# A change to a kernel

A Trainium2 kernel in raw Bass. Each change is traced through the code before it is run; then its result is given, and at the end why.

## The kernel

This version passes the check below. Parts that the changes do not touch are left out, as marked.

~~~python
import concourse.bass as bass
from concourse import mybir
from contextlib import ExitStack
F32 = mybir.dt.float32
I32 = mybir.dt.int32
F16 = mybir.dt.float16
BF16 = mybir.dt.bfloat16
ALU = mybir.AluOpType
ACT = mybir.ActivationFunctionType
AX = mybir.AxisListType
P = 128
N = 6250
D = 256
DC = D // P
NT = -(-N // P)
# ... lines 16 to 18 left out
R, H0, HD0 = 8, 8, 32
H1, HD1 = 4, 64
E0, F0 = 32, 64
E1, F1 = 8, 1024
EPS = 1e-5
W0 = D + H0
G = 2
GE = G * P
GROUPS0 = (E + NT * (GE - 1)) // GE + 1
SG = 4
STEPS0 = -(-GROUPS0 // SG)
ST = SG * G
WK = P // H0
WS0 = WK // SG
WIN0 = -(-STEPS0 // WS0)
STEPS = WIN0 * WS0
# ... lines 35 to 41 stand in the diff
NOWHERE = float(1 << 20)
BITS = 64
assert BITS ** SG <= 1 << 24 and NT <= BITS
assert STEPS % RING == 0 and WS0 == 4 and GROUPS0 <= STEPS0 * SG <= GT and GC * P >= GT
class Chain:
    def __init__(self, eng, sem):
        self.eng, self.sem, self.n = eng, sem, 0
    def link(self, ins):
        ins.then_inc(self.sem, 1)
        self.n = self.n + 1
        self.eng.wait_ge(self.sem, self.n)
class Count:
    def __init__(self, stage, name, ahead):
        self.sem, self.ahead = stage.sem(name), ahead
    def start(self, eng):
        eng.sem_inc(self.sem, self.ahead)
# ... lines 58 to 61 left out
class Landed:
    def __init__(self, stage, name, slots, dmas=1):
        self.sems, self.step = [stage.sem(f"{name}{u}") for u in range(slots)], 16 * dmas
    def start(self, eng):
        for sem in self.sems:
            eng.sem_inc(sem, self.step)
    def slot(self, eng, i, u):
        eng.wait_ge(self.sems[u], (i + 1) * self.step)
    def all(self, eng, n):
        for u, sem in enumerate(self.sems):
            eng.wait_ge(sem, ((n - u + len(self.sems) - 1) // len(self.sems) + 1) * self.step)
class Stage:
    def __init__(self, nc, name):
        self.nc, self.name, self.ctx, self.sems = nc, name, ExitStack(), []
# ... lines 76 to 82 left out
    def sb(self, name, shape, dt=F32, side="left"):
        return self.ctx.enter_context(self.nc.sbuf_tensor(f"{self.name}_{name}", shape, dt, side=side))
    def banks(self, n=8):
        return [self.ctx.enter_context(self.nc.psum_tensor(f"{self.name}_bank{i}", [P, 512], F32)) for i in range(n)]
    def sem(self, name):
        self.sems.append(self.nc.alloc_semaphore(f"{self.name}_{name}"))
        return self.sems[-1]
    def block(self):
        return self.ctx.enter_context(self.nc.Block())
def col(ap, start, size=1):
    out = ap[:, start:start + size] if isinstance(start, int) else ap[:, bass.ds(start, size)]
    if size == 1 and len(ap.shape) > 2:
        names = " ".join("abcd"[: len(ap.shape) - 2])
        out = out.rearrange(f"p o {names} -> p (o {names})")
    return out
def flat(ap):
    names = " ".join("abcd"[: len(ap.shape) - 1])
    return ap.rearrange(f"p {names} -> p ({names})")
def rows(ap, start, size):
    return ap[start:start + size, :] if isinstance(start, int) else ap[bass.ds(start, size), :]
def tiles(eng, n, unroll, body, base=0):
# ... lines 104 to 123 left out
    def __init__(self, nc, s, k, banks, known=None, work=None):
        self.nc, self.k, self.banks = nc, k, banks
        self.mean, self.rstd = known or (s.sb("mean", [P, NT]), s.sb("rstd", [P, NT]))
        self.tmp, self.var, self.sd = (s.sb(n, [P, NT]) for n in ("tmp", "var", "sd"))
        self.xn = s.sb("xn", [P, 2, D]) if work is None else work[:, 0:2, :]
        self.dve = s.sem("dve")
        self.var_ok, self.sd_ok = s.sem("var_ready"), s.sem("sd_ready")
        self.xn_ok = Count(s, "xn_ready", 2)
        self.t_ps = Count(s, "xnT_in_psum", 2)
        self.t_ok = Count(s, "xnT_ready", 2)
# ... lines 134 to 139 left out
        ch.n = ch.n + t1 - t0
# ... lines 141 to 196 left out
def registers(nc, eng, ap, top):
    return nc.values_load_multi_w_load_instructions(ap, engines=(eng,), min_val=0, max_val=top,
                                                    skip_runtime_bounds_check_because="the tables are built on the chip, within the bound")[1]
def relation_rows(nc, a, k):
    with Stage(nc, "rows") as s:
        bank = s.banks()
# ... lines 203 to 209 left out
        HW, CW = R * W0, R * W0 + R * H0
        PW = 2 * (-(-CW // 10))
        pieces = [(o, min(o + PW, CW)) for o in range(0, CW, PW)]
        NP = len(pieces)
        assert NP == 5 and pieces[-1][0] < HW and PW <= 512
        wcat = [s.sb(f"w_{n}", [P, DC, CW], F16) for n in ("high", "low")]
        xh = [s.sb(f"xnT_{n}", [P, 2, D], F16) for n in ("high", "low")]
        hb = s.sb("h_rows", [P, 2, R, W0])
        ends_i, ends_f = s.sb("line_end_i", [1, 2, 2 * GE], I32), s.sb("row_zero", [1, GE])
        e_row, e_type = (s.sb(n, [EP, EL], I32) for n in ("edge_rows", "edge_type"))
        first, junk = s.sb("first_dst", [NT, NF], I32), s.sb("junk", [P, NF])
        lim, pos, pos_i = s.sb("limit", [NT, 2]), s.sb("position", [NT, 2]), s.sb("position_i", [NT, 2], I32)
        win = s.sb("window", [NT, 2, GE], I32)
# ... lines 223 to 234 left out
        one, link, nxt = (s.sb(n, [WIN0, WK]) for n in ("one", "link", "next"))
        gate = s.sb("gates", [WIN0, 4, H0, K18])
        cleared, iotas, consts = s.sem("cleared"), s.sem("iotas"), s.sem("consts")
        loaded = [s.sem(f"x_loaded{j}") for j in range(4)]
        weights = [s.sem(f"weights_loaded{j}") for j in range(2)]
# ... lines 240 to 247 left out
        node_ok, node_st, turn_ok, turn_ps, turn_free = (s.sem(n) for n in ("nodes_ready", "nodes_stored", "arrays_ready", "arrays_in_psum", "arrays_kept"))
# ... lines 249 to 253 left out
        h_ps, h_ok = Count(s, "h_in_psum", NP), Count(s, "h_kept", NP)
        def w_turned(n, r):
            return (wcat[n][:, :, r * W0:r * W0 + D], bank[2 + r % 4][:, :].rearrange("p (c o) -> p c o", c=DC))
        def v_turned(n, i):
            c, j = divmod(i, 2)
            to = wcat[n][:, c, HW:CW].rearrange("p (r h) -> p r h", r=R) if j else wcat[n][:, c, 0:HW].rearrange("p (r w) -> p r w", r=R)[:, :, D:W0]
# ... lines 260 to 262 left out
        def vectors(eng, j, name):
            eng.wait_ge(cleared, 1)
            with nc.allow_non_contiguous_dma(reason="attention vectors, one word a lane"):
                for h in range(H0):
                    p0 = h * HD0 % P
                    eng.dma_start(ablk[p0:p0 + HD0, h * HD0 // P, j * H0 + h:j * H0 + h + 1],
                                  a[name][h:h + 1, :].rearrange("a b -> b a")).then_inc(attn_in, 16)
        @block.gpsimd
# ... lines 271 to 277 stand in the diff
            nc.gpsimd.iota(col_i[:, :], [[0, 1]], base=0, channel_multiplier=1).then_inc(iotas, 1)
            nc.gpsimd.memset(mask[:, :, :, :], 0.0).then_inc(cleared, 1)
            nc.gpsimd.memset(gate[:, :, :, :], 0.0).then_inc(cleared, 1)
            pool.wait_ge(line_st, 16 * 4)
            pool.wait_ge(pos_ok, 1)
            for j in range(2):
                nc.gpsimd.indirect_dma_start(win[:, j, :], None, k.dst_s.rearrange("(e o) -> e o", o=1),
                                             bass.IndirectOffsetOnAxis(pos_i[:, j:j + 1], 0)).then_inc(wins, 16)
# ... lines 286 to 636 left out
def attend0(nc, a, k):
    with Stage(nc, "sum") as s:
        bank = s.banks()
        pick_b, side_b, w_b, sum_b = bank[0:2], bank[2], bank[3], bank[4:8]
        DVE, PE = mybir.EngineType.DVE, mybir.EngineType.PE
        ring = s.sb("ring", [P, RING * ST, W0])
# ... lines 643 to 648 left out
        low, raw, seg, diff, ex = (s.sb(n, [P, GE]) for n in ("low", "raw", "segment_max", "under_max", "exp"))
        mask, gate = s.sb("masks", [P, 2, 3, MW]), s.sb("gates", [1, 2, 4, H0, K18])
        ends = s.sb("ends", [1, 2, H0, K18])
        S = H0 * K18 + 2
        links = s.sb("links", [1, 2 * S])
        carry, carry_c = s.sb("carry", [1, 2, WK, H0]), s.sb("carry_col", [P, 2])
        top, drop, fade = (s.sb(n, [1, H0]) for n in ("top", "drop", "fade"))
        gain = s.sb("gain", [P, H0])
        zero = s.sb("zero", [P, XW])
        forward, back = links[:, 0:H0 * K18], links[:, S - 2:S - 2 + H0 * K18]
# ... lines 659 to 664 stand in the diff
        off_ok, far_ok, turned, picked, rel_ok, kept_ok, part_ok, scored = (s.sem(n) for n in (
# ... lines 666 to 670 left out
        low_ok, top_ok, drop_ok, fade_ok, less_ok, gain_ps, gain_ok, faded = (s.sem(n) for n in (
            "low_ready", "top_ready", "drop_ready", "fade_ready", "fade_less_one", "gain_in_psum", "gain_ready", "faded"))
        minus_ok, zero_ok, zeroed, cleared = s.sem("minus_col_ready"), s.sem("zero_ready"), s.sem("zeroed"), s.sem("cleared")
        block = s.block()
        @block.gpsimd
        def _(pool):
# ... lines 677 to 684 left out
        def _(sp):
# ... lines 686 to 705 left out
        def _(act):
            act.wait_ge(minus_ok, 1)
            def turn(n):
# ... lines 709 to 725 left out
            def window(w):
                act.wait_ge(drop_ok, w + 1)
                nc.scalar.activation(fade[:, :], drop[:, :], ACT.Exp).then_inc(fade_ok, 1)
                act.wait_ge(diff_ok, w + 1)
                nc.scalar.activation(ex[:, :], diff[:, :], ACT.Exp).then_inc(exp_ok, 1)
                act.wait_ge(w_ps, w + 1)
                nc.scalar.activation(ring[:, w % 2 * WS0 * ST:(w % 2 + 1) * WS0 * ST, D:W0], w_b[:, 0:GE].rearrange("p (t h) -> p t h", h=H0), ACT.Copy).then_inc(w_ok, 1)
            turn(0)
            turn(1)
            for n in range(STEPS0 + LAG):
                if n + 2 < STEPS0:
# ... lines 737 to 744 stand in the diff
            nc.vector.memset(ends[:, :, :, :], 0.0)
            nc.vector.memset(links[:, :], 0.0)
            nc.vector.memset(score[:, :, :, :, :], 0.0)
            nc.vector.memset(k.acc[:, :, :], 0.0).then_inc(cleared, 1)
            v.wait_ge(cleared, 1)
            lane8 = k.iota[:, 0:R].rearrange("p (o r) -> p o r", o=1).broadcast_to([P, ST, R])
            spread = lambda t, n, w: t[:, n * ST:(n + 1) * ST].rearrange("p (t o) -> p t o", o=1).broadcast_to([P, ST, w])
            def relation(n):
                nc.vector.tensor_tensor(rel[:, n % 2, :, :], spread(k.type_f, n, R), lane8, ALU.is_equal).then_inc(rel_ok, 1)
# ... lines 754 to 758 left out
            def reduce(n):
                v.wait_ge(kept_ok, n + 1)
                nc.vector.reduce_sum(part[:, :, :], kept[:, :, :].rearrange("p t (r h) -> p t h r", r=R), AX.X).then_inc(part_ok, 1)
            def add_src(n):
                v.wait_ge(gathered[n % RING], (n // RING + 1) * ST * 16)
                v.wait_ge(part_ok, n + 1)
                o, z = n % WS0 * SG, n % RING * ST
                nc.vector.tensor_tensor(score[:, n // WS0 % 2, :, o:o + SG, :], part[:, :, :].rearrange("p (g j) h -> p j g h", j=G),
                                        ring[:, z:z + ST, D:W0].rearrange("p (g j) h -> p j g h", j=G), ALU.add).then_inc(scored, 1)
            def messages(m, half):
# ... lines 769 to 776 stand in the diff
                if g:
                    v.wait_ge(added, g)
                nc.vector.tensor_tensor(col(k.acc, b), sum_b[g % SG][:, 0:W0], col(k.acc, b), ALU.add).then_inc(added, 1)
            def leaky(w):
                v.wait_ge(score_ps, w + 1)
                nc.vector.tensor_scalar(low[:, :], side_b[:, 0:GE], 0.2, None, ALU.mult).then_inc(low_ok, 1)
                v.wait_ge(low_ok, w + 1)
                nc.vector.tensor_tensor(raw[:, :], side_b[:, 0:GE], low[:, :], ALU.max).then_inc(raw_ok, 1)
            def max_forward(w):
                v.wait_ge(tables_in[w % 2], (w // 2 + 1) * 32)
                v.wait_ge(raw_ok, w + 1)
                nc.vector.tensor_tensor_scan(seg[:, :], mask[:, w % 2, 0, 0:GE], raw[:, :], 0.0, ALU.mult, ALU.max).then_inc(seg_ok, 1)
            def max_backward(w):
                v.wait_ge(seg_ok, w * 2 + 1)
                nc.vector.tensor_tensor_scan(seg[:, ::-1], mask[:, w % 2, 0, GE:0:-1], seg[:, ::-1], 0.0, ALU.mult, ALU.max).then_inc(seg_ok, 1)
            def row_ends(w):
                v.wait_ge(ends_ps, w + 1)
                if w:
                    v.wait_ge(linked, w * 2)
                nc.vector.tensor_copy(ends[:, 0, :, 0:1], by_head(forward)[:, :, WK:WK + 1])
                nc.vector.tensor_copy(ends[:, :, :, 1:WK + 1], side_b[0:1, 0:2 * P].rearrange("o (j c h) -> o j h c", j=2, h=H0)).then_inc(ends_ok, 1)
            def link(w):
                v.wait_ge(ends_ok, w + 1)
                g, e = (t.rearrange("o j h c -> o j (h c)") for t in (gate[:, w % 2, 0:2], ends[:, :, :, :]))
                nc.vector.tensor_tensor_scan(forward, g[:, 0, :], e[:, 0, :], 0.0, ALU.mult, ALU.max).then_inc(linked, 1)
                nc.vector.tensor_tensor_scan(back[:, ::-1], g[:, 1, ::-1], e[:, 1, ::-1], 0.0, ALU.mult, ALU.max).then_inc(linked, 1)
            def carry_over(w):
                v.wait_ge(linked, w * 2 + 2)
                nc.vector.tensor_tensor(carry[:, :, :, :].rearrange("o j c h -> o j h c"), met, gate[:, w % 2, 2:4, :, 0:WK], ALU.mult).then_inc(carry_ok, 1)
            def new_top(w):
                v.wait_ge(carry_ok, w + 1)
                nc.vector.tensor_tensor(top[:, :], carry[:, 0, 0, :], by_head(back)[:, :, 1], ALU.max).then_inc(top_ok, 1)
                v.wait_ge(top_ok, w + 1)
                nc.vector.tensor_tensor(drop[:, :], carry[:, 0, 0, :], top[:, :], ALU.subtract).then_inc(drop_ok, 1)
            def carry_columns(w):
                v.wait_ge(carry_ps, w + 1)
                nc.vector.tensor_copy(carry_c[:, :], side_b[:, 2 * P:2 * P + 2]).then_inc(carry_c_ok, 1)
            def under_max(w):
                v.wait_ge(carry_c_ok, w + 1)
                for j in range(2):
                    nc.vector.scalar_tensor_tensor(seg[:, :], mask[:, w % 2, 1 + j, 0:GE], carry_c[:, j:j + 1], seg[:, :], ALU.mult, ALU.max).then_inc(max_ok, 1)
                    v.wait_ge(max_ok, w * 2 + j + 1)
                nc.vector.tensor_tensor(diff[:, :], raw[:, :], seg[:, :], ALU.subtract).then_inc(diff_ok, 1)
            def less_one(w):
                v.wait_ge(fade_ok, w + 1)
                nc.vector.tensor_scalar(fade[:, :], fade[:, :], -1.0, None, ALU.add).then_inc(less_ok, 1)
            def rescale(w, b):
                v.wait_ge(gain_ps, w + 1)
                if w:
                    v.wait_ge(added, w * WK)
                nc.vector.tensor_scalar(gain[:, :], side_b[:, GAIN:GAIN + H0], 1.0, None, ALU.add).then_inc(gain_ok, 1)
                v.wait_ge(gain_ok, w + 1)
                to = col(k.acc, b)
                nc.vector.tensor_tensor(to[:, D:W0], to[:, D:W0], gain[:, :], ALU.mult)
                rows_ = to[:, 0:D].rearrange("p (h d) -> p h d", h=H0)
                nc.vector.tensor_tensor(rows_, rows_, gain[:, :].rearrange("p (h o) -> p h o", o=1).broadcast_to([P, H0, HD0]), ALU.mult).then_inc(faded, 1)
# ... lines 833 to 887 stand in the diff
        def _(pe):
            def pick(n):
                b = unpacked(nc, PE, k.blocks[0:1, n:n + 1], BITS, SG, NT - 1)
# ... lines 891 to 896 left out
            def total(m, j):
# ... lines 898 to 902 left out
                for u in range(G):
                    t = j * G + u
                    last = nc.tensor.matmul(sum_b[j][:, 0:W0], hot[:, m % 3, t, :], ring[:, m % RING * ST + t, :], start=(u == 0), stop=(u == G - 1))
                last.then_inc(summed, 1)
            def turn_scores(w):
                pe.wait_ge(scored, min((w + 1) * WS0, STEPS0))
                for j in range(G):
                    last = nc.tensor.transpose(side_b[:, j * P:(j + 1) * P], score[:, w % 2, j, :, :].rearrange("p g h -> p (g h)"), k.ident[:, :])
                last.then_inc(score_ps, 1)
            def turn_ends(w):
                pe.wait_ge(seg_ok, w * 2 + 2)
                nc.tensor.transpose(side_b[0:1, 0:P], seg[:, GE - 1:GE], k.ident[:, :])
                nc.tensor.transpose(side_b[0:1, P:2 * P], seg[:, 0:1], k.ident[:, :]).then_inc(ends_ps, 1)
            def turn_carry(w):
                pe.wait_ge(carry_ok, w + 1)
                for j in range(2):
                    last = nc.tensor.transpose(side_b[:, 2 * P + j:2 * P + j + 1], carry[:, j, :, :].rearrange("o c h -> o (c h)"), k.ident[0:1, 0:1])
                last.then_inc(carry_ps, 1)
            def turn_weights(w):
                pe.wait_ge(exp_ok, w + 1)
                for j in range(G):
                    last = nc.tensor.transpose(w_b[:, 0:GE].rearrange("p (g j h) -> p j g h", j=G, h=H0)[:, j], ex[:, j * P:(j + 1) * P], k.ident[:, :])
                last.then_inc(w_ps, 1)
            def spread_fade(w, m):
                pe.wait_ge(less_ok, w + 1)
                pe.wait_ge(hot_ok, m + 1)
# ... lines 929 to 955 stand in the diff
    return [((word >> (width * j)) & (bits - 1)).with_bounds(min_val=0, max_val=top) for j in range(n)]
# ... lines 957 to 964 stand in the diff
        self.expert = s.sb("expert", [1, self.tiles], I32)
    def work_in(self, s, bank):
        experts, top, self.bank = self.K, self.top, bank
        K, T = experts, self.tiles
# ... lines 969 to 976 left out
        self.running = s.sb("running", [P, K, NT])
        self.count, self.start_row, self.count_i = s.sb("count", [P, K]), s.sb("start_row", [P, K]), s.sb("count_i", [P, K], I32)
# ... lines 979 to 988 left out
    def choose(self, v, ch, t0=0, t1=NT):
        nc, K, n = self.nc, self.K, t1 - t0
# ... lines 991 to 1004 left out
    def vector(self, v, ch):
        nc, K = self.nc, self.K
# ... lines 1007 to 1018 left out
        ch.link(nc.vector.tensor_copy(self.total[:, :, :], self.work[:, :, :].rearrange("p t e -> p e t")))
# ... lines 1020 to 1026 stand in the diff
        ch.link(nc.vector.tensor_tensor_scan(self.start_row[:, :], self.count[:, :], self.count[:, :], 0.0, ALU.add, ALU.bypass))
        ch.link(nc.vector.tensor_tensor(self.start_row[:, :], self.start_row[:, :], self.count[:, :], ALU.subtract))
# ... lines 1029 to 1038 left out
        T = self.tiles
# ... lines 1040 to 1055 left out
        self.lane, self.first = (s.sb(x, [P, n]) for x in ("lane_of", "tile_of"))
        self.place_i, self.iota16 = s.sb("place_i", [P, n], I32), s.sb("iota16", [P, P], BF16)
        self.low = s.sb("slot_lanes", [P, tiles])
# ... lines 1059 to 1065 left out
    def slots(self, v, ch):
# ... lines 1067 to 1078 left out
        T = self.slot_tiles
        for b, step in enumerate(self.steps):
# ... lines 1081 to 1090 left out
    def slot_codes(self, out):
        T = self.slot_tiles
# ... lines 1093 to 1095 left out
        for b, step in enumerate(self.steps):
# ... lines 1097 to 1101 left out
def moe0(nc, a, k):
    with Stage(nc, "moe0") as s:
        bank = s.banks()
        CH, AHEAD, XN = 7, 4, 8
# ... lines 1106 to 1108 left out
        route = Route(nc, s, k, E0, 1)
        route.work_in(s, bank)
        T = route.tiles
# ... lines 1112 to 1118 left out
        spare = flat(route.pick[0][:, :, :])[:, 0:4 * D].rearrange("p (u f) -> p u f", u=4)
# ... lines 1120 to 1124 left out
        w1, w2 = s.sb("w1", [P, DC, E0, F0]), s.sb("w2", [F0, E0, D])
        b1, b2 = s.sb("b1", [P, E0, F0]), s.sb("b2", [P, E0, D])
        x = b2[:, 0:AHEAD * CH, :].rearrange("p (n t) f -> p n t f", n=AHEAD)
        hid, hT = s.sb("hidden", [P, 4, P]), s.sb("hidden_T", [F0, 4, P])
        router, loaded, loaded_b, rw_ps, rw_ok = (s.sem(n) for n in ("router_loaded", "weights_loaded", "biases_loaded", "router_in_psum", "router_ready"))
        x_in = [s.sem(f"x_loaded{u}") for u in range(AHEAD)]
        dve, mean_ok, node_ok, stat_ok, var_ok, sd_ok = (s.sem(n) for n in ("dve", "mean_ready", "x_ready", "stats_ready", "var_ready", "sd_ready"))
# ... lines 1132 to 1136 left out
        x_ps = Count(s, "x_in_psum", 8)
        x_ok, h_ps, h_ok, ht_ps, ht_ok, y_ps, y_add, y_ok = (Count(s, n, 4) for n in (
            "xT_ready", "hidden_in_psum", "hidden_ready", "hidden_T_in_psum", "hidden_T_ready", "y_in_psum", "y_biased", "y_ready"))
# ... lines 1140 to 1301 left out
        def _(pe):
# ... lines 1303 to 1335 left out
            def turn(i, slot):
# ... lines 1337 to 1341 left out
            def four(n, i, half):
# ... lines 1343 to 1355 left out
                for u in range(4):
                    ht_ok.done(pe, n + u)
                    x_ok.done(pe, n + 4 + u)
                    nc.tensor.matmul(bank[2 * u + 1][:, 0:D], hT[:, u, :], col(w2, e[u]), start=True, stop=True).then_inc(y_ps.sem, 1)
            for u in range(4):
                turn(0, u)
            with pe.Fori(0, T // 8) as i:
                for half in range(2):
                    four(i * 8 + half * 4, i, half)
# ... lines 1365 to 1401 stand in the diff
        CH, SLOTS, SETS = 7, 8, 4
        CHUNKS, GROUPS = NT // CH, NT // 4
# ... lines 1404 to 1414 left out
        loaded, cleared, wt_ps, wt_ok, v_ps, v_ok = (s.sem(n) for n in ("weights_loaded", "cleared", "wT_in_psum", "wT_ready", "v_in_psum", "v_ready"))
        brought = [s.sem(f"expert_rows_gathered{u}") for u in range(SLOTS)]
        node_ok, stat_ok, var_ok, sd_ok, dve = (s.sem(n) for n in ("x_summed", "stats_ready", "var_ready", "sd_ready", "dve"))
# ... lines 1418 to 1426 left out
        route = k.route1
# ... lines 1428 to 1442 left out
        def _(pool):
# ... lines 1444 to 1451 left out
            for n in range(GROUPS + 1):
                if n >= SETS:
                    pool.wait_ge(used, n - SETS + 1)
                for u in range(size(n)):
                    t = n * 4 + u
                    nc.gpsimd.indirect_dma_start(got[:, n % SETS, u, :], None, k.g_tab, bass.IndirectOffsetOnAxis(k.dst_i[:, t:t + 1], 0)).then_inc(arrived[n % SETS], 16)
                    nc.gpsimd.indirect_dma_start(left[:, n % SETS, u, :], None, k.l_tab, bass.IndirectOffsetOnAxis(k.src_i[:, t:t + 1], 0)).then_inc(arrived[n % SETS], 16)
        @block.sync
        def _(sp):
            sp.dma_start(w[:, :, 0:D], a["L1_gnn_weight"].rearrange("(c p) o -> p c o", p=P)).then_inc(loaded, 16)
            sp.wait_ge(cleared, 1)
            with nc.allow_non_contiguous_dma(reason="short vectors onto partitions"):
                for j, name in enumerate(("L1_gnn_attn_r", "L1_gnn_attn_l")):
                    for h in range(H1):
                        p0 = h * HD1 % P
                        sp.dma_start(ablk[p0:p0 + HD1, h * HD1 // P, j * H1 + h:j * H1 + h + 1],
# ... lines 1468 to 1474 stand in the diff
                sp.dma_start(k.g_tab[t * P:(t + 1) * P, :], g[:, t % SLOTS, :]).then_inc(stored[t % SLOTS], 16)
                sp.dma_start(k.l_tab[t * P:(t + 1) * P, :], g[:, t % SLOTS, D + H1:W]).then_inc(stored[t % SLOTS], 16)
# ... lines 1477 to 1479 left out
            def save(n):
                sp.wait_ge(x_ok, n + 1)
                if n < GROUPS:
# ... lines 1483 to 1489 stand in the diff
            for c, (t0, t1) in enumerate(parts):
# ... lines 1491 to 1501 left out
        def _(act):
# ... lines 1503 to 1535 left out
                nc.scalar.activation(out1[:, t % RING2, 0:D], xn1[:, t % RING2, :], ACT.Identity, scale=rstd2[:, (c + 1) % 2, 1, i:i + 1], bias=off2[:, t:t + 1]).then_inc(row_ok, 1)
# ... lines 1537 to 1544 stand in the diff
            for c, (t0, t1) in enumerate(parts):
# ... lines 1546 to 1560 left out
        def _(v):
# ... lines 1562 to 1664 left out
            def inverses(q):
# ... lines 1666 to 1673 stand in the diff
                weigh(n)
# ... lines 1675 to 1680 left out
            for c, (t0, t1) in enumerate(parts):
                part, half = slice(t0, t1), min(t0 + 4, t1)
                first, second = 2 * c + 2, 2 * c + 3
# ... lines 1684 to 1784 left out
B1 = 2 * P
SPARE = 2 + route_tiles(E1, 2, B1) % 2
T1 = route_tiles(E1, 2, B1) + route_tiles(E1, 2, B1) % 2
MC = F1 // P
XS, WS, HS = 64.0, 256.0, 64.0
def experts1(nc, a, k):
    with Stage(nc, "moe1") as s:
        bank = s.banks()
        Q = MC // 2
        route, DVE, PE, SC = k.route1, mybir.EngineType.DVE, mybir.EngineType.PE, mybir.EngineType.Activation
        k.weights.rest(s)
        w1, w2 = k.weights.w1, k.weights.w2
        lg, lb, b1 = s.sb("gain_T", [P, DC, E1]), s.sb("shift_T", [P, DC, E1]), s.sb("b1_T", [P, E1, MC])
        rows8, rowsb = s.sb("gain_rows", [E1, 2, D]), s.sb("b1_rows", [E1 * MC, P])
        b2 = s.sb("b2", [P, E1, D])
# ... lines 1800 to 1816 stand in the diff
            sp.dma_start(rows8[:, 0, :], a["L1_ffn_ln_g"]).then_inc(small, 16)
# ... lines 1818 to 1825 stand in the diff
            sent.start(pool)
            def load(n):
# ... lines 1828 to 1830 left out
                for h in range(2):
                    nc.gpsimd.indirect_dma_start(xi[:, n % 2, h, :], None, k.xn1, bass.IndirectOffsetOnAxis(k.slot_row[:, 2 * n + h:2 * n + h + 1], 0)).then_inc(tile_in[n % 2], 16)
            def scatter(n):
# ... lines 1834 to 1837 left out
                for h in range(2):
                    nc.gpsimd.indirect_dma_start(a["out"], bass.IndirectOffsetOnAxis(k.slot_node[:, 2 * n + h:2 * n + h + 1], 0), y[:, n % 2, h, :], None,
                                                 bounds_check=N - 1, oob_is_err=False, compute_op=ALU.add).then_inc(summed, 16)
# ... lines 1841 to 1844 left out
            for n in range(T1 - 2, T1):
                scatter(n)
# ... lines 1847 to 1858 stand in the diff
                for h in range(2):
                    last = nc.scalar.activation(y[:, u, h, :], y[:, u, h, :], ACT.Copy, scale=share[:, u, h:h + 1])
                last.then_inc(scaled.sem, 1)
            def turn(t, u, e):
# ... lines 1863 to 1868 left out
            def gelu(t, u, e):
                for q in range(Q):
                    h_ps.done(act, Q * t + q)
                    hs_ok.slot(act, Q * t + q)
                    for m in range(2):
                        last = nc.scalar.activation(hg[:, q, m * B1:(m + 1) * B1], bank[q][:, m * B1:(m + 1) * B1], ACT.Gelu,
                                                    scale=1.0 / (XS * WS), bias=col(b1[:, :, 2 * q + m], e))
                    last.then_inc(hg_ok.sem, 1)
# ... lines 1877 to 1904 stand in the diff
                scaled.slot(v, t)
                for j, mine in enumerate((k.slot_first, k.slot_second)):
                    last = nc.vector.tensor_tensor(either[:, u, j, :], tags[:, u, :, j], col(mine, t * 2, 2), ALU.mult)
                last.then_inc(either_ok, 1)
                v.wait_ge(either_ok, t + 1)
                nc.vector.tensor_tensor(share[:, u, :], either[:, u, 0, :], either[:, u, 1, :], ALU.add).then_inc(node_ok.sem, 1)
# ... lines 1911 to 1921 left out
            def split_h(t, u):
                for q in range(Q):
# ... lines 1924 to 1926 left out
                    f, high, low = hg[:, q, :], *(flat(part[:, u, 2 * q:2 * q + 2, :]) for part in hh)
                    nc.vector.tensor_scalar(high, f, HS, None, ALU.mult).then_inc(hhi_ok.sem, 1)
                    hhi_ok.done(v, Q * t + q)
                    nc.vector.scalar_tensor_tensor(low, f, HS, high, ALU.mult, ALU.subtract).then_inc(hs_ok.sem, 1)
            def result(i, u, e):
                y_ps.done(v, i * 2 + u)
                nc.vector.scalar_tensor_tensor(y[:, u], bank[6 + u][:, :].rearrange("p (h f) -> p h f", h=2), 1.0 / (HS * WS),
# ... lines 1934 to 1960 stand in the diff
                xe_ok.slot(pe, i * 2 + u)
# ... lines 1962 to 1965 left out
                last.then_inc(x_ps.sem, 1)
            def up(t, u, e):
                xs_ok.done(pe, t)
                for q in range(Q):
# ... lines 1970 to 1975 left out
                    last.then_inc(h_ps.sem, 1)
            def down(t, u, e):
                y_ok.slot(pe, t)
                hs_ok.done(pe, Q * t + Q - 1)
# ... lines 1980 to 2000 stand in the diff
    k = Kept()
    k.row_s = nc.dram_tensor("row_line", [E + 2 * GE], I32).ap()
# ... lines 2003 to 2014 left out
    k.l_tab = nc.dram_tensor("l_tab", [NPAD, H1], F32).ap()
# ... lines 2016 to 2022 stand in the diff
            k.rows0 = n.sb("rows0", [P, NT], I32)
# ... lines 2024 to 2033 left out
            k.slot_row, k.slot_node = (late.sb(n, [P, 2 * (T1 + 2)], I32, "right") for n in ("rows", "nodes"))
            k.weights = Weights(nc, late, a)
            k.slot_first, k.slot_second = (late.sb(n, [P, 2 * (T1 + 2)], F32, "right") for n in ("first", "second"))
# ... lines 2037 to 2058 left out
~~~

## The check

Each version is built for the chip and then run in the instruction-level simulator with its race detector on. The run must end, and the outputs must be finite and agree with the reference within bounds. A version can fail by a data race, a semaphore race, a deadlock, NaN or inf, wrong values, a read of memory that it has not written, or a refusal by the build. The simulator fills memory that was never written with NaN and refuses most reads of bytes that still belong to an earlier tile.

## Change 1, to the kernel above

~~~diff
--- before.py
+++ after.py
@@ -35,7 +35,7 @@
 GT = WIN0 * WK
 GC = -(-(GT + 1) // P)
 RING = 8
-LAG = WS0 + 1
+LAG = WS0 + 2
 K18 = WK + 2
 MW = GE + 4
 XW = D + 2
@@ -271,7 +271,7 @@
         def _(pool):
             nc.gpsimd.memset(ablk[:, :, :], 0.0).then_inc(cleared, 1)
             nc.gpsimd.memset(k.x[:, NT - 1, :], 0.0).then_inc(cleared, 1)
-            nc.gpsimd.memset(ends_i[:, 0, :], 0).then_inc(cleared, 1)
+            nc.gpsimd.iota(ends_i[:, 0, :], [[N * R // (2 * GE), 2 * GE]], base=0, channel_multiplier=0).then_inc(cleared, 1)
             nc.gpsimd.memset(ends_i[:, 1, :], 1 << 20).then_inc(cleared, 1)
             nc.gpsimd.memset(ends_f[:, :], -2.0).then_inc(cleared, 1)
             nc.gpsimd.iota(iota_i[:, :], [[1, GE]], base=0, channel_multiplier=0).then_inc(iotas, 1)
@@ -659,6 +659,10 @@
         by_head = lambda t: t.rearrange("o (h c) -> o h c", c=K18)
         met = links[:, :].rearrange("o (j n) -> o j n", j=2)[:, :, 0:H0 * K18].rearrange("o j (h c) -> o j h c", c=K18)[:, :, :, 0:WK]
         GAIN = 2 * P + 8
+        turn_at = {min((w + 1) * WS0, STEPS0 + 1): w for w in range(WIN0)}
+        weigh_at = {n + 1: w for n, w in turn_at.items()}
+        fade_at = {w * WS0 + LAG: w for w in range(WIN0)}
+        assert all(n + 2 <= w * WS0 + LAG for n, w in turn_at.items())
         gathered = [s.sem(f"gathered{u}") for u in range(RING)]
         near_in = [s.sem(f"local_rows_loaded{u}") for u in range(2)]
         tables_in = [s.sem(f"window_tables_loaded{u}") for u in range(2)]
@@ -737,8 +741,8 @@
                     turn(n + 2)
                 if 0 <= n - LAG + 1 < STEPS0:
                     one_hot(n - LAG + 1)
-                if n % WS0 == 0 and 0 < n // WS0 <= WIN0:
-                    window(n // WS0 - 1)
+                if n in weigh_at:
+                    window(weigh_at[n])
         @block.vector
         def _(v):
             nc.vector.tensor_scalar(minus[:, :], k.col[:, :], -1.0, None, ALU.mult).then_inc(minus_ok, 1)
@@ -769,8 +773,7 @@
                 v.wait_ge(w_ok, m // WS0 + 1)
                 t0 = m % RING * ST + half * ST // 2
                 to = ring[:, t0:t0 + ST // 2, 0:D].rearrange("p t (h d) -> p t h d", h=H0)
-                o = (m % WS0 * ST + half * ST // 2) * H0
-                by = w_b[:, o:o + ST // 2 * H0].rearrange("p (t h o) -> p t h o", t=ST // 2, o=1).broadcast_to([P, ST // 2, H0, HD0])
+                by = ring[:, t0:t0 + ST // 2, D:W0].rearrange("p t (h o) -> p t h o", o=1).broadcast_to([P, ST // 2, H0, HD0])
                 nc.vector.tensor_tensor(to, to, by, ALU.mult).then_inc(msg_ok, 1)
             def add(g, b):
                 v.wait_ge(summed, g + 1)
@@ -833,55 +836,50 @@
                 v.wait_ge(faded, w + 1)
             new = None
             for n in range(STEPS0 + LAG + 1):
-                m, w = n - LAG, n // WS0 - 1
+                m = n - LAG
                 scoring, adding, late = n < STEPS0, 0 <= m < STEPS0, 0 < m <= STEPS0
-                turning, fading = n % WS0 == 0 and 0 <= w < WIN0, n % WS0 == 1 and 0 <= w < WIN0
+                turning, weighing, fading = n in turn_at, n in weigh_at, n in fade_at
                 old = new
                 new = unpacked(nc, DVE, k.blocks[0:1, m:m + 1], BITS, SG, NT - 1) if adding else None
-                opening = adding and m % WS0 > 0
                 if scoring:
                     relation(n)
-                if opening:
+                if weighing:
+                    carry_columns(weigh_at[n])
+                if adding:
                     messages(m, 0)
-                if opening and turning:
+                if weighing:
+                    under_max(weigh_at[n])
+                if turning and adding:
                     messages(m, 1)
-                if fading:
-                    less_one(w)
                 if turning:
-                    leaky(w)
-                if turning:
-                    max_forward(w)
+                    leaky(turn_at[n])
+                    max_forward(turn_at[n])
                 if late:
                     add(m * SG - 2, old[2])
                 if turning:
-                    max_backward(w)
+                    max_backward(turn_at[n])
                 if scoring:
                     keep(n)
                 if late:
                     add(m * SG - 1, old[3])
-                if adding and not opening:
-                    messages(m, 0)
-                if turning:
-                    row_ends(w)
                 if scoring:
                     reduce(n)
                 if turning:
-                    link(w)
-                    carry_over(w)
-                if adding and not (opening and turning):
+                    row_ends(turn_at[n])
+                    link(turn_at[n])
+                    carry_over(turn_at[n])
+                if adding and not turning:
                     messages(m, 1)
                 if turning:
-                    new_top(w)
+                    new_top(turn_at[n])
+                if weighing:
+                    less_one(weigh_at[n])
                 if fading:
-                    rescale(w, new[0])
+                    rescale(fade_at[n], new[0])
                 if adding:
                     add(m * SG, new[0])
-                if turning:
-                    carry_columns(w)
                 if scoring:
                     add_src(n)
-                if turning:
-                    under_max(w)
                 if adding:
                     add(m * SG + 1, new[1])
         @block.tensor
@@ -929,27 +927,26 @@
                 nc.tensor.matmul(side_b[:, GAIN:GAIN + H0], hot[0:1, m % 3, 0, :], fade[0:1, :], start=True, stop=True).then_inc(gain_ps, 1)
             pick(0)
             for n in range(STEPS0 + LAG):
-                m, w = n - LAG, n // WS0 - 1
+                m = n - LAG
                 adding = 0 <= m < STEPS0
-                turning, fading = n % WS0 == 0 and 0 <= w < WIN0, n % WS0 == 1 and 0 <= w < WIN0
-                if turning:
-                    turn_scores(w)
-                if fading:
-                    spread_fade(w, m)
-                if turning:
-                    turn_ends(w)
+                if n in turn_at:
+                    turn_scores(turn_at[n])
+                if n in fade_at:
+                    spread_fade(fade_at[n], m)
                 if adding:
                     total(m, 0)
                     total(m, 1)
                 if n + 1 < STEPS0:
                     pick(n + 1)
-                if turning:
-                    turn_carry(w)
+                if n in turn_at:
+                    turn_ends(turn_at[n])
+                if n in weigh_at:
+                    turn_weights(weigh_at[n])
                 if adding:
                     total(m, 2)
                     total(m, 3)
-                if turning:
-                    turn_weights(w)
+                if n in turn_at:
+                    turn_carry(turn_at[n])
 def unpacked(nc, eng, ap, bits, n, top):
     word = registers(nc, eng, ap, bits ** n - 1)[0]
     width = bits.bit_length() - 1
@@ -957,8 +954,8 @@
 def route_tiles(experts, top, step=P):
     return (N * top + experts * (step - 1)) // step
 class Route:
-    def __init__(self, nc, s, k, experts, top, spare=0, step=P):
-        self.nc, self.k, self.K, self.top = nc, k, experts, top
+    def __init__(self, nc, s, k, experts, top, spare=0, step=P, least=0):
+        self.nc, self.k, self.K, self.top, self.least = nc, k, experts, top, least
         self.step, self.shift = step, step.bit_length() - 1
         self.tiles = route_tiles(experts, top, step) + spare
         self.place = [s.sb(f"place{j}", [P, NT]) for j in range(top)]
@@ -1020,7 +1017,7 @@
         ch.link(nc.vector.memset(self.reset, 1.0))
         ch.link(nc.vector.memset(self.reset[:, :, 0:1], 0.0))
         ch.link(nc.vector.tensor_tensor_scan(flat(self.running[:, :, :]), flat(self.reset), flat(self.total[:, :, :]), 0.0, ALU.mult, ALU.add))
-        ch.link(nc.vector.tensor_scalar(self.count[:, :], self.running[:, :, NT - 1], float(self.step - 1), None, ALU.add))
+        ch.link(nc.vector.tensor_scalar(self.count[:, :], self.running[:, :, NT - 1], float(self.least), float(self.step - 1), ALU.max, ALU.add))
         ch.link(nc.vector.tensor_copy(self.count_i[:, :], self.count[:, :]))
         ch.link(nc.vector.tensor_scalar(self.count_i[:, :], self.count_i[:, :], self.shift, self.shift, ALU.arith_shift_right, ALU.logical_shift_left))
         ch.link(nc.vector.tensor_copy(self.count[:, :], self.count_i[:, :]))
@@ -1365,37 +1362,43 @@
 class Weights:
     def __init__(self, nc, s, a):
         self.nc, self.a = nc, a
-        self.w2 = [[s.sb(f"w2_{n}{m}", [P, E1 * D], F16, "right") for m in range(AHEAD)] for n in ("high", "low")]
+        self.early = s.sb("early", [P, EARLY, 2048], F32, "right")
         self.stage = s.sb("stage", [P, 3, 2048], F32, "right")
-        self.staged = [s.sem(f"staged{u}") for u in range(3)]
+        self.staged = [s.sem(f"staged{u}") for u in range(EARLY + 3)]
         self.high_ok, self.low_ok = s.sem("high_ready"), s.sem("low_ready")
     def rest(self, s):
         self.w1 = [s.sb(f"w1_{n}", [P, DC, E1 * F1], F16) for n in ("high", "low")]
-        for t, n in zip(self.w2, ("high", "low")):
-            t.extend(s.sb(f"w2_{n}{m}", [P, E1 * D], F16) for m in range(AHEAD, MC))
+        self.w2 = [s.sb(f"w2_{n}", [P, E1, MC * D], F16) for n in ("high", "low")]
+    def first(self, e):
+        return 2 * e - 1 if e else 0
+    def second(self, e):
+        return min(2 * e + 2, PIECES - 1)
+    def place(self, n):
+        return (self.early[:, n, :], n, 1) if n < EARLY else (self.stage[:, (n - EARLY) % 3, :], EARLY + (n - EARLY) % 3, (n - EARLY) // 3 + 1)
     def part(self, n):
-        staged = self.stage[:, n % 3, :]
-        if AHEAD <= n < AHEAD + E1:
-            e = n - AHEAD
+        staged = self.place(n)[0]
+        if n == 0 or n % 2 and n < PIECES - 1:
+            e = (n + 1) // 2
             return (lambda: [t[:, :, e * F1:(e + 1) * F1] for t in self.w1]), staged.rearrange("p (c h) -> p c h", c=DC), self.a["L1_ffn_W1"][e].rearrange("(c p) h -> p c h", p=P)
-        m = n if n < AHEAD else n - E1
-        return ((lambda: [t[m][:, :].rearrange("p (e d) -> p e d", e=E1) for t in self.w2]), staged.rearrange("p (e d) -> p e d", e=E1),
-                self.a["L1_ffn_W2"][:, m * P:(m + 1) * P, :].rearrange("e p d -> p e d"))
+        e = n // 2 - 1 if n < PIECES - 1 else E1 - 1
+        return ((lambda: [t[:, e, :].rearrange("p (m d) -> p m d", m=MC) for t in self.w2]), staged.rearrange("p (m d) -> p m d", m=MC),
+                self.a["L1_ffn_W2"][e].rearrange("(m p) d -> p m d", p=P))
     def load(self, sp, n):
-        if n >= 3:
+        if n >= EARLY + 3:
             sp.wait_ge(self.low_ok, n - 2)
         _, to, src = self.part(n)
-        sp.dma_start(to, src).then_inc(self.staged[n % 3], 16)
+        sp.dma_start(to, src).then_inc(self.staged[self.place(n)[1]], 16)
     def high(self, act, n):
         to, src, _ = self.part(n)
-        act.wait_ge(self.staged[n % 3], 16 * (n // 3 + 1))
+        _, sem, turn = self.place(n)
+        act.wait_ge(self.staged[sem], 16 * turn)
         self.nc.scalar.activation(to()[0], src, ACT.Copy, scale=WS).then_inc(self.high_ok, 1)
     def low(self, v, n):
         to, src, _ = self.part(n)
         v.wait_ge(self.high_ok, n + 1)
         high, low = to()
         self.nc.vector.scalar_tensor_tensor(low, src, WS, high, ALU.mult, ALU.subtract).then_inc(self.low_ok, 1)
-PIECES, AHEAD = 2 * E1, 3
+PIECES, EARLY = 2 * E1, 2
 def attend1(nc, a, k):
     with Stage(nc, "gnn1") as s:
         bank = s.banks()
@@ -1468,7 +1471,7 @@
                                      a[name][h:h + 1, :].rearrange("a b -> b a")).then_inc(loaded, 16)
             sp.dma_start(wr[:, :, :], a["L1_ffn_Wr"].rearrange("(c p) e -> p c e", p=P)).then_inc(router, 16)
             sp.dma_start(br[:, :], a["L1_ffn_br"].rearrange("(o e) -> o e", o=1).broadcast_to([P, E1])).then_inc(router, 16)
-            for n in range(AHEAD):
+            for n in range(EARLY):
                 k.weights.load(sp, n)
             for t in range(NT):
                 sp.wait_ge(g_ok, t + 1)
@@ -1483,7 +1486,7 @@
                     sp.dma_start(a["out"][n * 4 * P:(n + 1) * 4 * P, :].rearrange("(t p) f -> p t f", p=P), k.x[:, n * 4:n * 4 + 4, :]).then_inc(saved, 16)
                 else:
                     sp.dma_start(a["out"][(NT - 1) * P:N, :], k.x[0:TAIL, NT - 1, :]).then_inc(saved, 16)
-            for n in range(AHEAD, AHEAD + 3):
+            for n in range(EARLY, EARLY + 3):
                 k.weights.load(sp, n)
             for n in range(2):
                 save(n)
@@ -1537,8 +1540,6 @@
             def roots(q):
                 act.wait_ge(var2_ok, q + 1)
                 nc.scalar.activation(sd2[:, q % 2], var2[:, q % 2], ACT.Sqrt).then_inc(sd2_ok, 1)
-            for n in range(AHEAD):
-                k.weights.high(act, n)
             for n in range(2):
                 exps(n)
             roots(0)
@@ -1666,8 +1667,6 @@
                 p = q % 2
                 v.wait_ge(sd2_ok, q + 1)
                 rsqrt_newton(nc, ch, rstd2[:, p], tmp2[:, p], var2[:, p], sd2[:, p])
-            for n in range(AHEAD):
-                k.weights.low(v, n)
             v.wait_ge(router, 32)
             ch.link(nc.vector.memset(pairs[:, :, :, :, :], 1.0))
             for n in range(2):
@@ -1800,17 +1799,20 @@
         xi, xe = s.sb("tile", [P, 2, 2, XW]), s.sb("tile_T", [P, 2, DC, B1])
         tags, either, share = s.sb("tags", [P, 2, 2, 2]), s.sb("weighed_tags", [P, 2, 2, 2]), s.sb("share", [P, 2, 2])
         xh = [s.sb(f"x_{n}", [P, 2, DC, B1], F16) for n in ("high", "low")]
-        hg = s.sb("hidden", [P, Q, 2 * B1])
-        hh = [s.sb(f"hidden_{n}", [P, 2, MC, B1], F16) for n in ("high", "low")]
+        hg = k.weights.early[:, 0, :].rearrange("p (q b) -> p q b", q=Q)
+        hh = [k.weights.early[:, 1, :].bitcast(F16).rearrange("p (u m b) -> p u m b", u=2, m=MC), s.sb("hidden_low", [P, 2, MC, B1], F16)]
         y = s.sb("y", [P, 2, 2, D])
         small, small_ps, small_ok = s.sem("small_loaded"), s.sem("small_in_psum"), s.sem("small_ready")
         tile_in, summed = [s.sem(f"tile_loaded{u}") for u in range(2)], s.sem("rows_summed")
-        either_ok = s.sem("tags_weighed")
+        either_ok, b2_in = s.sem("tags_weighed"), s.sem("b2_loaded")
         tag_ok, node_ok, scaled, sent = Count(s, "tags_ready", 2), Count(s, "nodes_ready", 2), Count(s, "y_scaled", 2), Count(s, "y_sent", 2)
         x_ps, xe_ok, xs_ok, y_ps, y_ok = (Count(s, n, 2) for n in (
             "x_in_psum", "xe_ready", "x_split", "y_in_psum", "y_ready"))
         h_ps, hg_ok, hs_ok = Count(s, "hidden_in_psum", Q), Count(s, "hidden_ready", Q), Count(s, "hidden_split", Q)
         xhi_ok, hhi_ok = Count(s, "x_high", 2), Count(s, "hidden_high", Q)
+        OPEN = E1 // 2
+        def after(t):
+            return [n for n in (2 * t + 2, 2 * t + 3) if n < PIECES]
         block = s.block()
         @block.sync
         def _(sp):
@@ -1818,8 +1820,8 @@
             sp.dma_start(rows8[:, 1, :], a["L1_ffn_ln_b"]).then_inc(small, 16)
             sp.dma_start(rowsb[:, :], a["L1_ffn_b1"].rearrange("e (m p) -> (e m) p", p=P)).then_inc(small, 16)
             v = a["L1_ffn_b2"].rearrange("e h -> (e h)").rearrange("(o n) -> o n", o=1)
-            sp.dma_start(flat(b2[:, :, :]), v.broadcast_to([P, v.shape[1]])).then_inc(small, 16)
-            for n in range(AHEAD + 3, PIECES):
+            sp.dma_start(flat(b2[:, :, :]), v.broadcast_to([P, v.shape[1]])).then_inc(b2_in, 16)
+            for n in range(EARLY + 3, PIECES):
                 k.weights.load(sp, n)
         @block.gpsimd
         def _(pool):
@@ -1847,12 +1849,11 @@
             pool.wait_ge(summed, 32 * T1)
         @block.scalar
         def _(act):
-            for n in range(AHEAD, AHEAD + E1):
-                k.weights.high(act, n)
-            act.wait_ge(small_ok, 1)
             xe_ok.start(act)
             hg_ok.start(act)
             scaled.start(act)
+            k.weights.high(act, 0)
+            act.wait_ge(small_ok, 1)
             def scale(t, u):
                 node_ok.done(act, t)
                 y_ok.done(act, t)
@@ -1877,28 +1878,32 @@
             e = registers(nc, SC, route.expert[0:1, 0:2], E1 - 1)
             turn(0, 0, e[0])
             turn(1, 1, e[1])
-            for n in range(AHEAD + E1, PIECES):
-                k.weights.high(act, n)
+            k.weights.high(act, 1)
             gelu(0, 0, e[0])
-            with act.Fori(0, T1 // 2) as i:
-                e = registers(nc, SC, route.expert[0:1, bass.ds(i * 2, 4)], E1 - 1)
+            def pair(i, early):
+                e = registers(nc, SC, route.expert[0:1, i * 2:i * 2 + 4] if early else route.expert[0:1, bass.ds(i * 2, 4)], E1 - 1)
                 for u in range(2):
+                    if early:
+                        for n in after(i * 2 + u):
+                            k.weights.high(act, n)
                     turn(i * 2 + 2 + u, u, e[2 + u])
                     if u:
                         scale(i * 2, 0)
                     gelu(i * 2 + 1 + u, 1 - u, e[1 + u])
                 scale(i * 2 + 1, 1)
+            for i in range(OPEN):
+                pair(i, True)
+            with act.Fori(OPEN, T1 // 2) as i:
+                pair(i, False)
         @block.vector
         def _(v):
-            v.wait_ge(small, 64)
+            for n in (xs_ok, xhi_ok, hs_ok, hhi_ok, y_ok, tag_ok, node_ok):
+                n.start(v)
             v.wait_ge(small_ps, 1)
             for j, t in ((0, lg), (1, lb)):
                 nc.vector.tensor_scalar(t[:, :, :], bank[7][:, j * DC * E1:(j + 1) * DC * E1].rearrange("p (c e) -> p c e", c=DC), XS, None, ALU.mult)
             nc.vector.tensor_copy(b1[:, :, :], bank[7][:, 4 * E1:4 * E1 + E1 * MC].rearrange("p (e m) -> p e m", e=E1)).then_inc(small_ok, 1)
-            for n in range(AHEAD, AHEAD + E1):
-                k.weights.low(v, n)
-            for n in (xs_ok, xhi_ok, hs_ok, hhi_ok, y_ok, tag_ok, node_ok):
-                n.start(v)
+            k.weights.low(v, 0)
             def target(t, u):
                 tag_ok.done(v, t)
                 sent.slot(v, t)
@@ -1934,27 +1939,35 @@
                                                col(b2, e).rearrange("p (o f) -> p o f", o=1).broadcast_to([P, 2, D]), ALU.mult, ALU.add).then_inc(y_ok.sem, 1)
             split_x(0, 0)
             split_x(1, 1)
-            for n in range(AHEAD + E1, PIECES):
-                k.weights.low(v, n)
+            k.weights.low(v, 1)
+            v.wait_ge(k.weights.low_ok, EARLY)
             split_h(0, 0)
-            with v.Fori(0, T1 // 2) as i:
-                e = registers(nc, DVE, route.expert[0:1, bass.ds(i * 2, 2)], E1 - 1)
+            v.wait_ge(b2_in, 16)
+            def pair(i, early):
+                e = registers(nc, DVE, route.expert[0:1, i * 2:i * 2 + 2] if early else route.expert[0:1, bass.ds(i * 2, 2)], E1 - 1)
                 for u in range(2):
+                    if early:
+                        for n in after(i * 2 + u):
+                            k.weights.low(v, n)
                     target(i * 2 + u, u)
                     split_x(i * 2 + 2 + u, u)
                     split_h(i * 2 + 1 + u, 1 - u)
                     result(i, u, e[u])
+            for i in range(OPEN):
+                pair(i, True)
+            with v.Fori(OPEN, T1 // 2) as i:
+                pair(i, False)
         @block.tensor
         def _(pe):
-            pe.wait_ge(small, 64)
+            for n in (x_ps, h_ps, y_ps):
+                n.start(pe)
+            pe.wait_ge(small, 48)
             for j in range(2):
                 for c in range(DC):
                     o = (j * DC + c) * E1
                     nc.tensor.transpose(bank[7][:, o:o + E1], rows8[:, j, c * P:(c + 1) * P], k.ident[0:E1, 0:E1])
             nc.tensor.transpose(bank[7][:, 4 * E1:4 * E1 + E1 * MC], rowsb[:, :], k.ident[0:E1 * MC, 0:E1 * MC]).then_inc(small_ps, 1)
             pe.wait_ge(small_ok, 1)
-            for n in (x_ps, h_ps, y_ps):
-                n.start(pe)
             passes = ((0, 0), (0, 1), (1, 0))
             def turn(i, u):
                 pe.wait_ge(tile_in[u], (i + 1) * 32)
@@ -1980,21 +1993,28 @@
                 for h in range(2):
                     for m in range(MC):
                         for n, (pw, ph) in enumerate(passes):
-                            last = nc.tensor.matmul(bank[6 + u][:, h * D:(h + 1) * D], hh[ph][:, u, m, h * P:(h + 1) * P], w2[pw][m][:, bass.ds(e * D, D)],
+                            last = nc.tensor.matmul(bank[6 + u][:, h * D:(h + 1) * D], hh[ph][:, u, m, h * P:(h + 1) * P], col(w2[pw], e)[:, m * D:(m + 1) * D],
                                                     start=(m == 0 and n == 0), stop=(m == MC - 1 and n == 2))
                 last.then_inc(y_ps.sem, 1)
-            pe.wait_ge(k.weights.low_ok, AHEAD + E1)
             e = registers(nc, PE, route.expert[0:1, 0:2], E1 - 1)
             turn(0, 0)
             turn(0, 1)
+            pe.wait_ge(k.weights.low_ok, k.weights.first(0) + 1)
             up(0, 0, e[0])
-            pe.wait_ge(k.weights.low_ok, PIECES)
-            with pe.Fori(0, T1 // 2) as i:
-                e = registers(nc, PE, route.expert[0:1, bass.ds(i * 2, 3)], E1 - 1)
+            def pair(i, early):
+                e = registers(nc, PE, route.expert[0:1, i * 2:i * 2 + 3] if early else route.expert[0:1, bass.ds(i * 2, 3)], E1 - 1)
                 for u in range(2):
                     turn(i + 1, u)
+                    if early:
+                        pe.wait_ge(k.weights.low_ok, k.weights.first(min(i * 2 + 1 + u, E1 - 1)) + 1)
                     up(i * 2 + 1 + u, 1 - u, e[1 + u])
+                    if early:
+                        pe.wait_ge(k.weights.low_ok, k.weights.second(i * 2 + u) + 1)
                     down(i * 2 + u, u, e[u])
+            for i in range(OPEN):
+                pair(i, True)
+            with pe.Fori(OPEN, T1 // 2) as i:
+                pair(i, False)
 class Kept:
     pass
 def build(nc, a):
@@ -2016,7 +2036,7 @@
     with Stage(nc, "all") as s:
         k.iota, k.ident, k.before, k.ones = (s.sb(n, [P, P]) for n in ("iota", "ident", "before", "ones"))
         k.col = s.sb("col", [P, 1])
-        k.route1 = Route(nc, s, k, E1, 2, SPARE, B1)
+        k.route1 = Route(nc, s, k, E1, 2, SPARE, B1, 1)
         with Stage(nc, "nodes") as n:
             k.acc, k.stats = n.sb("acc", [P, NT, W0]), n.sb("stats", [P, NT, 6])
             k.x = k.acc[:, :, 0:D]
~~~

### Trace

1. The hunks in order.
- `LAG` 5→6.
- `ends_i[:, 0, :]` becomes an iota of step 97.
- New tables `turn_at`, `weigh_at`, `fade_at`.
- ACT runs `window` at `weigh_at`.
- `messages` reads its weights from `ring[..., D:W0]` instead of `w_b`.
- The DVE and PE loops of `attend0` are reordered around `side_b`, `sum_b`, `w_b`.
- `Route` gets `least`, and its count gets max-then-add.
- `Weights` gets `early` (2 pieces), `stage` (3), 5 semaphores, a new piece order, and `w2` as [P, E1, MC*D].
- `attend1` loads 2+3 pieces and converts none.
- `experts1` aliases `hg` and `hh[0]` onto `early`, splits off `b2_in`, and peels four pairs (`OPEN = E1 // 2`).

2. Iota. N*R//512 = 50000//512 = 97, so the last value is 97*511 = 49567, below 50000. It has 512 int32 elements on one lane. The `cleared` count is unchanged. The padding then names valid rows. The consumers of `ends_i` are left out.

3. Schedule, middle windows. Window w turns at n=4w+4, weighs at 4w+5 and fades at 4w+6, where m=4w. `messages(4w)` waits for `w_ok` w+1. ACT produces it at 4w+5, and `turn_weights(w)` sits in that PE iteration, so the order is feasible. `total(m, 0)` and `total(m, 1)` need messages that DVE issues before row_ends, so `ends_ps` can arrive. `carry_columns` waits for `carry_ps` from the end of the previous PE iteration, whose totals need only adds already issued. No cycle is seen in the printed lines.

4. Ring. Step n uses slot n%8 and is totalled in iteration n+6. Its successor n+8 is first read at iteration n+8, so lag 6 fits ring 8. ACT writes weights for slots (w%2)*4 to +3 at 4w+5, after `add_src(4w+3)`. The step that reuses slot 4w follows `total(4w)`. `messages` writes columns 0:D and reads D:W0, which ACT filled under `w_ok`. Both operands are SBUF on the same partitions. This closes.

5. `side_b` is touched by PE writes and DVE reads, and the PSUM page says to guard by bank × quadrant, not address. In a middle window:
- `turn_ends` waits `seg_ok` 2w+2, which follows leaky's reads through `raw_ok`.
- `turn_carry` waits `carry_ok`, after row_ends.
- `spread_fade` waits `less_ok`, after carry_columns, because `under_max` waits `carry_c_ok`.
- `turn_scores(w)` waits `scored` 4w+4. That comes from `add_src(4w+3)`, after `rescale(w-1)` at n=4w+2, whose read is waited by `gain_ok`.

All four are ordered.

6. Does the tail keep that last order? The key is `min((w + 1) * WS0, STEPS0 + 1)` and the wait is `min((w + 1) * WS0, STEPS0)`. E is not printed. `STEPS % RING == 0` is asserted. As an example, E=50000 gives GROUPS0 = 62495//256+1 = 245, STEPS0 = 62, WIN0 = 16, STEPS = 64, which satisfies the assert. The key's cap changes anything only when STEPS0%4 is 1 or 2.

7. Run by hand with 62. Window 14 turns at 60, weighs at 61 and fades at 14*4+6 = 62. Window 15 turns at 63. `turn_scores(15)` waits `scored` ≥ 62, and the 62nd increment is `add_src(61)` at DVE iteration 61. But `rescale(14)`, which reads `side_b[:, GAIN:GAIN + H0]`, is at DVE iteration 62, after it. So `scored` no longer orders the two.

8. Does something else order them? PE iteration 62 holds `spread_fade(14, 56)`, then `total(56, 0..3)`. There is no pick (63 < 62 is false), no turn and no weigh. DVE iteration 62 issues `messages(56, 0)`, `add(222)`, `add(223)`, `messages(56, 1)`, and then `rescale(14)`. The totals of m=56 can need messages 56 and sum banks freed by adds up to 223, all issued before rescale. `add(224)` is later, and totals of 56 cannot need it. The waits at lines 898 to 902 are left out, but their purpose needs nothing after rescale. PE may therefore reach `turn_scores(15)` and write columns 0:256 of `side_b` while the gain read of columns 264:272 in the same bank is unordered with it. The PSUM page counts disjoint columns of one bank × quadrant as a collision.

9. The old loop at 62 steps: fade(14) was at n=61, before `add_src(61)`, so the `scored` wait covered it. The ordering loss is new.

10. Other residues. With STEPS0%4 = 1, turn and previous fade share iteration STEPS0+1: PE issues turn_scores and then spread_fade while leaky reads the bank, again unordered. With residue 3 or 0, add_src of the final step follows rescale and the order holds. In time, the gap in step 7 is wide: the gain read starts right after `messages(56, 1)` and the totals still have matmuls to run, so only an ordering-based detector sees it.

11. Weights. Pieces: n=0 and odd n up to 13 are W1 of experts 0..7; even n 2..14 are W2 of 0..6; 15 is W2 of 7. `first(e)` = 2e-1 and `second(7)` = 15 agree. `load(n)` for n≥5 waits `low_ok` n-2, which covers piece n-3, the previous holder of the slot. `after(t)` for t=0..6 covers 2..15. Tile t has expert ≤ t because `least` 1 gives every expert a tile, so `second(t)` covers `down(t)`.

12. Loop order there: PE at t=0 waits `low_ok` 2 and then 3. DVE issues low 0 and 1 beforehand and 2 and 3 at t=0. ACT issues high 2 and 3 ahead of `turn(2)`. At t=7 `after` is empty and the waits ask for 14 and 16, already produced. No cycle.

13. Aliases. `hg` lies on early piece 0. `gelu(0)` waits `h_ps`, and `up(0)` waits `low_ok` ≥ 1, so piece 0 has been read. `hh[0]` is early piece 1 as 4096 halves = 2*8*256. `v.wait_ge(k.weights.low_ok, EARLY)` precedes `split_h(0, 0)`. Both close.

14. Space. Right side 48→40 KiB. `w2` rest 40→64 KiB. `hg` and hidden_high give back 16. The net is zero. `b2` is waited under `b2_in` before `result`. `small` drops to 48 with three DMAs. The tensor_scalar with max then add is an ordinary two-op form.

15. Weighing. The expert pipeline looks sound, and its riskiest new access is closed by `v.wait_ge(k.weights.low_ok, EARLY)`. The attention tail is the weak place: `turn_scores` of the last window against `rescale` of the one before, on `side_b`, has no ordering wait when STEPS0 leaves remainder 1 or 2. The forecast is a race on that PSUM bank. The doubt rests on the unprinted E and on how strictly the detector treats disjoint columns of a bank.

Verdict before the run: it fails with a data race (chance of passing: 50 in 100).

### Result

The version failed with a data race.

~~~text
PsumBankConflict: PSUM bank conflict (core 0): PE WRITE(sum_bank2) and the earlier DVE READ(sum_bank2) both use PSUM bank 2, partitions 0-31, and nothing orders them: the earlier instruction is DVE instruction #1878 and engine PE is only synchronized with DVE instructions through #1877.
Prior Instruction I-17051 : DVE TensorScalarPtr wait:S[sum_added]>=416 out=[dt.float32@sum_gain_set:[[8, 128], [1, 8]]] in=[dt.float32@sum_bank2_set+264:[[512, 128], [1, 8]], 1] op0=AluOpType.add reverse0=False op1=AluOpType.bypass reverse1=False apply_transpose=False is_tensor_scalar_addr=False is_scalar_tensor_tensor=False is_tensor_tensor_scan=False negate_second_output=False  update:S[sum_gain_ready]++1
Current Instruction I-25554 :  PE Matmult wait:S[sum_scored]>=110 out=[dt.float32@sum_bank2_set:[[512, 128], [1, 128]]] in=[dt.float32@all_ident_set:[[128, 128], [1, 128]], dt.float32@sum_score_set+256:[[512, 128], [1, 128]]] start_tensor_calc=True stop_tensor_calc=True is_transpose=True tile_size=(128, 128) tile_position=(0, 0) 
~~~

## Trying a fix

Step 7 holds, with other numbers. The DVE read waits `added` 416, hence `rescale(26)` at iteration 110; the PE write waits `scored` 110, hence `turn_scores(27)` at 111. `add_src(109)` precedes that rescale. The transpose needs a wait on the gain read.

~~~diff
--- before.py
+++ after.py
@@ -905,4 +905,6 @@
             def turn_scores(w):
                 pe.wait_ge(scored, min((w + 1) * WS0, STEPS0))
+                if w:
+                    pe.wait_ge(gain_ok, w)
                 for j in range(G):
                     last = nc.tensor.transpose(side_b[:, j * P:(j + 1) * P], score[:, w % 2, j, :, :].rearrange("p g h -> p (g h)"), k.ident[:, :])
~~~

`gain_ok` reaches w when the gain read of `rescale(w - 1)` completes. That rescale stands in DVE iteration 4w+2, before every turn here, 110 before 111 at the tail, and its `spread_fade` precedes the turn on PE, so no cycle arises. The next increment needs `spread_fade(w)`, issued after this wait. No space or count changes. The main risk is a second fault in the padded rows or in the expert stage, which the race stopped short of showing. Chance of passing: 82 in 100.

The patched version passed the check.

The pass bears out the cause: nothing else failed, and the race is gone. The patched version was not run on a chip. The patch cures the fault; in uncapped windows `scored` already gave this order, so the wait adds none there. It gives up only the overlap of the last transposes with the gain read. With remainder 1, not met here, PE would wait before the `spread_fade` that `rescale` needs and hang.

## Why change 1 failed

The deciding rule is the PSUM page's in the Trainium skill: guard by bank × quadrant, not address. Before the change `rescale(26)` ran at n = 109, ahead of `add_src(109)`, so the `scored` wait covered its read. On a chip, an overlap of the two raises `PSUM_COLLISION` and can spoil the gain. Whether they overlap in time was not run.

The trace in hindsight. The forecast was right. Steps 6 to 8 decided it: the capped key, the `scored` wait that the cap left too weak, and the gain read one iteration later. Step 9 names the old protection correctly.

Steps 6 and 7 guessed E and used 62 steps; the message gives 110, with the same remainder 2, so windows 14 and 15 become 26 and 27. Step 8 rested on the left-out waits of `total`, and step 4 on left-out gather waits. Step 10's remark that only an ordering-based detector sees the fault is an estimate that no run tested.

Step 15 is wrong in counting remainder 1 for this pair. There PE issues `turn_scores` before the `spread_fade` that raises `gain_ps`, and `rescale` waits for `gain_ps`, so the gain read is ordered after the transposes. An unordered pair with remainder 1 is the one in step 10, `spread_fade` against `leaky`.

The result settles the doubt about disjoint columns: the checker objects by bank. Step 10's second ordering fault needs remainder 1, so the patched version does not meet it at 110 steps.

To carry over. When a software pipeline's schedule is moved and its last trip is capped, recount for that last window which earlier accesses by another engine to a shared PSUM bank its capped semaphore wait still covers, counting any columns of the same bank × quadrant as a conflict.
